# A change to a kernel

A Trainium2 kernel in raw Bass. Each change is traced through the code before it is run; then its result is given, and at the end why.

## The inputs

From the reference program:

~~~python
kernel_name = 'mk_gnn_ffn_d1_gnn_r8_32ab7c'
~~~

The reference program's inputs, by name, type and shape:

~~~text
x: float32 [12500, 256]
src: int32 [212500]
dst: int32 [212500]
L0_gnn_W_layer: float32 [256, 256]
L0_gnn_b_layer: float32 [256]
L0_gnn_w_a1: float32 [1, 256]
L0_gnn_b_a1: float32 [1]
L0_gnn_w_a2: float32 [1, 256]
L0_gnn_b_a2: float32 [1]
L0_ffn_W_gat: float32 [256, 16]
L0_ffn_att_src: float32 [4, 4]
L0_ffn_att_dst: float32 [4, 4]
L0_ffn_b_gat: float32 [16]
L0_ffn_ln_gamma: float32 [16]
L0_ffn_ln_beta: float32 [16]
L0_ffn_W1: float32 [4, 256, 512]
L0_ffn_b1: float32 [4, 512]
L0_ffn_W2: float32 [4, 512, 256]
L0_ffn_b2: float32 [4, 256]
L0_ffn_edge_index: int32 [2, 131072]
~~~

## The kernel

This version passes the check below. Parts that the changes do not touch are left out, as marked.

~~~python
from contextlib import ExitStack, contextmanager
import numpy as np
import concourse.bass as bass
from concourse import mybir
FP32 = mybir.dt.float32
I32 = mybir.dt.int32
ALU = mybir.AluOpType
ACT = mybir.ActivationFunctionType
AX = mybir.AxisListType
P = 128
NODES = 12500
D = 256
TILES = -(-NODES // P)
PADDED = TILES * P
LAST = NODES - (TILES - 1) * P
W = 2048
HEADER_PARTS = 125
HEADERS = NODES // HEADER_PARTS
EXPERTS, HEADS, HID = 4, 4, 512
HE = HEADS * EXPERTS
EPS = 1e-5
BIG = 1e30
TAG = 0x20000000
TAG_FLOAT = float(np.array([TAG], np.int32).view(np.float32)[0])
LOW = (1 << 14) - 1
PAD_ROW = PADDED - 1
GW_IN = 24
ROW = D + 2
U = 16
class Graph:
    def __init__(self, edges, step_unit):
        self.edges = edges
        self.tiles = -(-(edges + NODES) // P)
        self.cols = 16 * -(-self.tiles // 16)
        self.steps = U * -(-(self.tiles + TILES - 1) // U)
        self.jj = -(-(self.cols + TILES) // P)
        self.q = self.jj * P
GNN = Graph(212500, U)
GATE = Graph(131072, U)
class Tally:
    def __init__(self, sem, start=0):
        self.sem, self.base, self.local = sem, start, 0
    def add(self, ins, k=1):
        ins.then_inc(self.sem, k)
        self.local += k
        return self.base + self.local
    @property
    def n(self):
        return self.base + self.local
@contextmanager
def loop(eng, count, *tallies):
    starts = [t.n for t, _ in tallies]
    with eng.Fori(0, count) as i:
        for (t, per), s in zip(tallies, starts):
            t.base, t.local = s + i * per, 0
        yield i
    for (t, per), s in zip(tallies, starts):
        assert t.local == per, (t.local, per)
        t.base, t.local = s + count * per, 0
def halves(v, j):
    x = v.rearrange("p (x b l) -> p x b l", b=2, l=1 << j)
    return x[:, :, 0, :], x[:, :, 1, :]
def turn_buffers():
    c, order = 0, []
    for k in range(1, 11):
        c = (c + k) % 2
    c = (c + 1 + 11) % 2
    for k in range(12, 19):
        c = (c + 1) % 2
        order.append(c)
        c = (c + 1 + (k - 12)) % 2
        order.append(c)
        c = (c + 1 + 10) % 2
    order.append(c)
    return order
def program(nc, a, out, consts):
    ctx = ExitStack()
    with ctx:
        def sb(name, shape, dt=FP32):
            return ctx.enter_context(nc.sbuf_tensor(name, shape, dt))
        def sem(name):
            return ctx.enter_context(nc.semaphore(name))
        def dram(name, shape, dt=FP32):
            return nc.dram_tensor(name, shape, dt, kind="Internal").ap()
        h_table = dram("h_table", (PADDED, ROW))
        stash = dram("stash", (GNN.steps // 8, P, 8, D))
        x1_rows = dram("x1_rows", (PADDED, D))
        xT_tiles = dram("xT_tiles", (TILES, P, 2 * P))
        gate_table = dram("gate_table", (PADDED, GW_IN))
        y_rows = dram("y_rows", (PADDED, EXPERTS * D))
        gnn_blocks = dram("gnn_blocks", (P, GNN.jj), I32)
        gate_blocks = dram("gate_blocks", (P, GATE.jj), I32)
        gate_blocks_f = dram("gate_blocks_f", (1, GATE.q))
        last_steps = dram("last_steps", (TILES, 1), I32)
        R1 = sb("R1", [P, GATE.q * GW_IN])
        WK = sb("WK", [P, 17552])
        FK = sb("FK", [P, GATE.q])
        FI = sb("FI", [P, GATE.q])
        S, E, A = WK[:, 0:4112], WK[:, 4112:11792], WK[:, 11792:17552]
        sort_bufs = [S[:, 0:W], S[:, W:2 * W]]
        spare = E[:, 0:1024]
        XR = R1[:, 0:TILES * D].rearrange("p (t d) -> p t d", d=D)
        ACC = R1[:, 0:TILES * 257].rearrange("p (t d) -> p t d", d=257)
        G = R1[:, :].rearrange("p (q w) -> p q w", w=GW_IN)
        KS = A[:, 0:GNN.q]
        GI, GR = A[:, GNN.q:2 * GNN.q], A[:, 2 * GNN.q:3 * GNN.q]
        ident, iota_row = sb("ident", [P, P]), sb("iota_row", [P, P])
        signs, part_id = sb("signs", [P, 8]), sb("part_id", [P, 1])
        stat = sb("stat", [P, TILES, 2])
        rstd, shift = sb("rstd", [P, TILES]), sb("shift", [P, TILES])
        eps = sb("eps", [P, 1])
        att, att_prod = sb("att", [P, 2, HE]), sb("att_prod", [P, 2, HE])
        gate_w = sb("gate_w", [P, 2, GW_IN])
        idx_slots = sb("idx_slots", [P, U], I32)
        col, row, carry = sb("col", [P, 2]), sb("row", [1, 2 * P]), sb("carry", [1, P + 1])
        ccol = sb("ccol", [P, 1])
        ps = ctx.enter_context(nc.psum_tensor("ps", [P, 8 * 512], FP32))
        nb = A[:, GNN.q:]
        xn = [nb[:, s * 256:(s + 1) * 256] for s in range(2)]
        xT = [nb[:, 512 + s * 256:768 + s * 256] for s in range(2)]
        lin = [nb[:, 1024 + s * 258:1024 + (s + 1) * 258] for s in range(2)]
        w_nat = nb[:, 1540:2052].rearrange("p (k d) -> p k d", k=2)
        wa = nb[:, 2052:2056].rearrange("p (k w) -> p k w", k=2)
        bcol = nb[:, 2056:2058]
        ba = nb[0:1, 2058:2060]
        proj = nb[:, 2400:2916].rearrange("p (k n) -> p k n", k=2)
        bias_row, ones_row = nb[0:1, 2916:3174], nb[0:1, 3400:3528]
        bn = E[:, 1024:1024 + 6 * TILES].rearrange("p (t s) -> p t s", s=6)
        psT = [ps[:, 2048 + s * 512:2048 + s * 512 + 256] for s in range(2)]
        psL = [ps[:, 3072 + s * 512:3072 + s * 512 + 258] for s in range(2)]
        consts_in, w_in = sem("consts_in"), sem("w_in")
        x_in = [sem(f"x_in{c}") for c in range(7)]
        filled, keys_in = sem("filled"), sem("keys_in")
        dve_done, to_turn, turned = sem("dve_done"), sem("to_turn"), sem("turned")
        stat_ready, std_ready = sem("stat_ready"), sem("std_ready")
        prep_turned, prep_copied, proj_ready = sem("prep_turned"), sem("prep_copied"), sem("proj_ready")
        xn_ready, xn_turned, xT_ready = sem("xn_ready"), sem("xn_turned"), sem("xT_ready")
        lin_ready, lin_copied = sem("lin_ready"), sem("lin_copied")
        rows_out = [sem(f"rows_out{s}") for s in range(2)]
        xT_out = [sem(f"xT_out{s}") for s in range(2)]
        stashed = [sem(f"stashed{h}") for h in range(2)]
        rows_in = [sem(f"rows_in{h}") for h in range(4)]
        a_kept = sem("a_kept")
        idx_ready, idx_staged = sem("idx_ready"), sem("idx_staged")
        landed = [sem(f"landed{s}") for s in range(U)]
        rows_kept = sem("rows_kept")
        blocks_ready, blocks_out, blocks_in = sem("blocks_ready"), sem("blocks_out"), sem("blocks_in")
        hot_ready, summed, added = sem("hot_ready"), sem("summed"), sem("added")
        ones_set = sem("ones_set")
        xg_in = [sem(f"xg_in{s}") for s in range(2)]
        xg_last = sem("xg_last")
        xg_used, x1_ready, x1_out = sem("xg_used"), sem("x1_ready"), sem("x1_out")
        gate_w_in, gate_w_ready = sem("gate_w_in"), sem("gate_w_ready")
        weights_in = sem("weights_in")
        xe_in = [sem(f"xe_in{s}") for s in range(2)]
        hid_ready, gelu_done = sem("hid_ready"), sem("gelu_done")
        y_ready, y_copied = sem("y_ready"), sem("y_copied")
        y_out = [sem(f"y_out{s}") for s in range(2)]
        exp_ready, exp_done = sem("exp_ready"), sem("exp_done")
        agg_ready, agg_done = sem("agg_ready"), sem("agg_done")
        gate_in, gates_need = sem("gate_in"), sem("gates_need")
        fin_in = [sem(f"fin_in{s}") for s in range(4)]
        fin_ready = sem("fin_ready")
        fin_out = [sem(f"fin_out{s}") for s in range(4)]
        block = ctx.enter_context(nc.Block())
        NP2 = TILES // 2
        GNN_KEPT = 2 * GNN.steps // U
        GATE_KEPT = 2 * GATE.steps // U
        GNN_HOTS = GNN.steps + 8
        g_scan = [R1[:, i * GNN.q:(i + 1) * GNN.q] for i in range(16)]
        a12 = R1[:, 14 * GNN.q:16 * GNN.q].rearrange("p (q w) -> p q w", w=2)
        f_scan = [WK[:, i * GATE.q:(i + 1) * GATE.q] for i in range(13)]
        first_rows = R1[:, 0:U * ROW].rearrange("p (s w) -> p s w", w=ROW)
        gbuf = [v.rearrange("p (s w) -> p s w", w=257) for v in
                (S[:, 0:U * 257], R1[:, TILES * 257:TILES * 257 + U * 257])]
        hot = E[:, 0:U * P].rearrange("p (s n) -> p s n", n=P)
        blk_row = E[0:1, 2048:2048 + GNN.q]
        gate_slots = WK[:, 16400:16400 + U * GW_IN].rearrange("p (s w) -> p s w", w=GW_IN)
        xin = [E[:, 4096 + s * 1792:4096 + (s + 1) * 1792].rearrange("p (t d) -> p t d", d=D)
               for s in range(2)]
# ... lines 181 to 185 left out
        b2_all = WK[:, 15360:16384].rearrange("p (e d) -> p e d", e=EXPERTS)
        b1_cols = sb("b1_cols", [P, 16])
        keep, block_rows = f_scan[11], f_scan[12]
        last_col, last_row = sb("last_col", [P, 1], I32), sb("last_row", [1, TILES], I32)
        def tiles_of(first, n):
            return WK[:, first:first + TILES * n].rearrange("p (t n) -> p t n", n=n)
# ... lines 192 to 197 left out
        GROUPS = TILES // 2
        @block.sync
        def _(sp):
# ... lines 201 to 204 left out
            def load_keys(rows, cols, parts):
                n = rows.shape[0] // parts
                r, c = (sort_bufs[i].bitcast(I32) for i in range(2))
                sp.dma_start(r[0:parts, 0:n], rows.rearrange("(p c) -> p c", p=parts)).then_inc(keys_in, 16)
                sp.dma_start(c[0:parts, 0:n], cols.rearrange("(p c) -> p c", p=parts)).then_inc(keys_in, 16)
                sp.dma_start(r[0:HEADER_PARTS, n:n + HEADERS], consts["headers"]).then_inc(keys_in, 16)
            load_keys(a["src"], a["dst"], HEADER_PARTS)
            x_tiles = a["x"][0:(TILES - 1) * P, :].rearrange("(t p) d -> p t d", p=P)
            for c in range(7):
                n = 14 if c < 6 else 13
                sp.dma_start(XR[:, 14 * c:14 * c + n, :], x_tiles[:, 14 * c:14 * c + n, :]).then_inc(x_in[c], 16)
            sp.dma_start(XR[0:LAST, TILES - 1, :], a["x"][(TILES - 1) * P:, :]).then_inc(x_in[6], 16)
# ... lines 217 to 225 left out
            def rows(table, width, base, pair):
                for s in range(2):
                    sp.wait_ge(lin_copied, base + pair * 2 + s + 1)
                    sp.dma_start(table[bass.ds((pair * 2 + s) * P, P), :], lin[s][:, 0:width]).then_inc(rows_out[s], 16)
# ... lines 230 to 234 left out
            for w, name in enumerate(("att_src", "att_dst")):
                sp.dma_start(att[:, w, :], a[name].rearrange("h e -> (h e)").partition_broadcast(P)).then_inc(gate_w_in, 16)
            with sp.Fori(0, GNN.steps // U) as i:
                for h in range(2):
                    for s in range(8 * h, 8 * h + 8):
# ... lines 240 to 247 left out
            for h in range(2):
                sp.wait_ge(stashed[h], 16 * (GNN.steps // U))
            def rows_back(n, h):
                sp.dma_start(gbuf[h // 2][:, 8 * (h % 2):8 * (h % 2) + 8, 0:D],
                             stash[bass.ds(n, 1)].rearrange("o p s d -> p (o s) d")).then_inc(rows_in[h], 16)
            for h in range(4):
                rows_back(h, h)
            with sp.Fori(1, GNN.steps // 32) as i:
                for h in range(4):
                    sp.wait_ge(summed, (i - 1) * 32 + 8 * h + 8)
# ... lines 258 to 280 left out
            for s in range(2):
                sp.wait_ge(rows_out[s], 16 * 2 * NP2)
                sp.wait_ge(xT_out[s], 16 * NP2)
            for k in range(2):
                sp.dma_start(w1[:, k, :].rearrange("p (e f) -> p e f", e=EXPERTS),
                             a["W1"].rearrange("e (k p) f -> k p e f", p=P)[k]).then_inc(weights_in, 16)
            sp.dma_start(w2, a["W2"].rearrange("e f d -> (e f) d").rearrange("(c p) d -> p c d", p=P)).then_inc(weights_in, 16)
            sp.dma_start(b1_cols[:, :], a["b1"].rearrange("e f -> (e f)").rearrange("(c p) -> p c", p=P),
                         allow_slow_non_contiguous=True).then_inc(weights_in, 16)
            sp.dma_start(b2_all.rearrange("p e d -> p (e d)"),
                         a["b2"].rearrange("e d -> (e d)").partition_broadcast(P)).then_inc(weights_in, 16)
            def load_xe(g, s):
                sp.dma_start(xe[:, s].rearrange("p t k n -> p t (k n)"),
                             xT_tiles[bass.ds(g * 2, 2), :, :].rearrange("t p n -> p t n")).then_inc(xe_in[s], 16)
            def store_y(g, s):
                sp.dma_start(y_rows[bass.ds(g * 2 * P, 2 * P), :].rearrange("(t p) n -> p t n", p=P),
                             ystage[:, s].rearrange("p t e d -> p t (e d)")).then_inc(y_out[s], 16)
            load_xe(0, 0)
            load_xe(1, 1)
            def next_group(g, s, load):
                sp.wait_ge(y_copied, (g + 1) * EXPERTS)
                store_y(g, s)
                if load:
                    load_xe(g + 2, s)
            with sp.Fori(0, GROUPS // 2 - 1) as i:
                for s in range(2):
                    next_group(i * 2 + s, s, True)
            next_group(GROUPS - 3, 0, True)
            next_group(GROUPS - 2, 1, False)
            next_group(GROUPS - 1, 0, False)
            sp.wait_ge(blocks_ready, 2)
            sp.dma_start(gate_blocks, f_scan[11][:, 0:GATE.jj].bitcast(I32)).then_inc(gate_in, 16)
            sp.wait_ge(gate_in, 16)
            sp.dma_start(f_scan[12][0:1, :].bitcast(I32), gate_blocks.rearrange("p (o j) -> o (p j)", o=1)).then_inc(gate_in, 16)
            sp.wait_ge(blocks_ready, 3)
            sp.dma_start(gate_blocks_f, f_scan[11][0:1, :]).then_inc(gate_in, 16)
            sp.wait_ge(gate_in, 48)
            sp.wait_ge(blocks_ready, 4)
            sp.dma_start(block_rows, gate_blocks_f[0, :].partition_broadcast(P)).then_inc(gate_in, 16)
            sp.wait_ge(blocks_ready, 5)
            for ap_, name in ((gat_bias, "b_gat"), (gamma, "ln_gamma"), (beta, "ln_beta")):
                sp.dma_start(ap_, a[name].partition_broadcast(P)).then_inc(gates_need, 16)
            sp.dma_start(last_steps, last_col[0:TILES, :],
                         allow_slow_non_contiguous=True).then_inc(gate_in, 16)
            sp.wait_ge(gate_in, 80)
            sp.dma_start(last_row[:, :], last_steps.rearrange("t o -> o t"),
                         allow_slow_non_contiguous=True).then_inc(gate_in, 16)
            for s in range(2):
                sp.wait_ge(y_out[s], 16 * (GROUPS // 2 + (1 - s)))
            sp.wait_ge(blocks_ready, 6)
            def load_mix(t, s):
                sp.dma_start(yin[:, s, :], y_rows[bass.ds(t * P, P), :]).then_inc(fin_in[s], 16)
                sp.dma_start(x1in[:, s, :], x1_rows[bass.ds(t * P, P), :]).then_inc(fin_in[s], 16)
            for s in range(4):
                load_mix(s, s)
            with sp.Fori(0, 23) as i:
                for s in range(4):
                    sp.wait_ge(fin_out[s], 16 * (i + 1))
                    load_mix(4 * i + 4 + s, s)
            for s in range(2):
                sp.wait_ge(fin_out[s], 16 * 24)
                load_mix(96 + s, s)
        @block.gpsimd
        def _(pool):
            r, c = (sort_bufs[i].bitcast(I32) for i in range(2))
            pool.memset(r, PAD_ROW).then_inc(filled, 1)
            pool.memset(c, 1).then_inc(filled, 1)
            pool.wait_ge(filled, 2)
            pool.memset(c[0:HEADER_PARTS, 1700:1700 + HEADERS], 0).then_inc(filled, 1)
            pool.memset(XR[:, TILES - 1, :], 0.0).then_inc(filled, 1)
            staged = Tally(idx_staged, 2 * GNN.steps // U)
            held = pool.alloc_register("held")
            pool.reg_mov(held, 0)
            def hold():
                pool.reg_add(held, held, 1)
            kept = Tally(rows_kept)
            slots_used = [0]
            def gather(s, table, dest):
                pool.indirect_dma_start(dest, None, table,
                                        bass.IndirectOffsetOnAxis(ap=idx_slots[:, s:s + 1], axis=0)
                                        ).then_inc(landed[s], 16)
            def gather_resident(g, table, idx, slot, dest):
                turns = g.steps // U
                base = slots_used[0]
                def keep(i, h):
                    for s in range(8 * h, 8 * h + 8):
                        pool.wait_ge(landed[s], (i + 1 + base) * 16)
                    return kept.add(pool.tensor_copy(dest(i, h), slot(h)))
                def stage(i, h):
                    pool.wait_ge(idx_staged, staged.add(pool.tensor_copy(
                        idx_slots[:, 8 * h:8 * h + 8], idx[:, bass.ds(i * U + 8 * h, 8)])))
                    hold()
                    for s in range(8 * h, 8 * h + 8):
                        gather(s, table, slot(h)[:, s - 8 * h] if len(slot(h).shape) == 3 else slot(h)[:, s - 8 * h:s - 8 * h + 1])
                for h in range(2):
                    stage(0, h)
                with loop(pool, turns - 1, (staged, 2), (kept, 2)) as i:
                    for h in range(2):
                        pool.wait_ge(rows_kept, keep(i, h))
                        stage(i + 1, h)
                for h in range(2):
                    keep(turns - 1, h)
                slots_used[0] += turns
            for s in range(2):
                pool.wait_ge(rows_out[s], 16 * NP2)
            def first_half(i, h, first):
                pool.wait_ge(idx_staged, 2 * i + h + 1)
                if not first:
                    pool.wait_ge(stashed[h], i * 16)
                    pool.wait_ge(a_kept, 2 * i + h - 1)
                hold()
                for s in range(8 * h, 8 * h + 8):
                    gather(s, h_table, first_rows[:, s, :])
            for h in range(2):
                first_half(0, h, True)
            with pool.Fori(1, GNN.steps // U) as i:
                for h in range(2):
                    first_half(i, h, False)
            slots_used[0] += GNN.steps // U
            for s in range(2):
                pool.wait_ge(rows_out[s], 16 * 2 * NP2)
            pool.wait_ge(x1_out, 16 * 7)
            pool.wait_ge(xn_ready, 2 * TILES)
            pool.memset(R1[:, GATE.steps * GW_IN:], 0.0)
            gather_resident(GATE, gate_table, FI.bitcast(I32),
                            lambda h: gate_slots[:, 8 * h:8 * h + 8, :],
                            lambda i, h: G[:, bass.ds(i * U + 8 * h, 8), :])
        @block.scalar
        def _(act):
            act.wait_ge(stat_ready, 1)
            act.activation(rstd[:, :], stat[:, :, 1], ACT.Sqrt, bias=eps[:, :]).then_inc(std_ready, 1)
            for k in range(4):
                act.wait_ge(prep_turned, 4)
                act.copy(proj[:, k % 2, (k // 2) * P:(k // 2 + 1) * P], ps[:, 2048 + k * P:2048 + (k + 1) * P]).then_inc(prep_copied, 1)
            act.wait_ge(prep_turned, 5)
            for kd in range(2):
                act.copy(proj[:, kd, D:D + 2], ps[:, 2560 + 2 * kd:2562 + 2 * kd]).then_inc(prep_copied, 1)
            act.copy(bias_row[0:1, D:D + 2], ps[0:1, 3072:3074]).then_inc(prep_copied, 1)
            def node_linear(phase, src):
                base, width = phase * TILES, (258, GW_IN)[phase]
                act.wait_ge(std_ready, 2 + 2 * phase)
                def pair(i, first):
                    for s in range(2):
                        t = i * 2 + s
                        if not first:
                            act.wait_ge(xn_turned, base + t - 1)
                        act.activation(xn[s], src(t), ACT.Identity, bias=shift[:, bass.ds(t, 1)],
                                       scale=rstd[:, bass.ds(t, 1)]).then_inc(xn_ready, 1)
                    for s in range(2):
                        t = i * 2 + s
                        act.wait_ge(xn_turned, base + t + 1)
                        if not first:
                            act.wait_ge(lin_ready, base + t - 1)
                            if phase:
                                act.wait_ge(xT_out[s], i * 16)
                        act.copy(xT[s], psT[s]).then_inc(xT_ready, 1)
                    for s in range(2):
                        t = i * 2 + s
                        act.wait_ge(lin_ready, base + t + 1)
                        if not first:
                            act.wait_ge(rows_out[s], (phase * NP2 + i) * 16)
                        act.copy(lin[s][:, 0:width], psL[s][:, 0:width]).then_inc(lin_copied, 1)
                pair(0, True)
                with act.Fori(1, NP2) as i:
                    pair(i, False)
            node_linear(0, lambda t: XR[:, bass.ds(t, 1), :].rearrange("p o d -> p (o d)"))
            act.wait_ge(idx_ready, 1)
            def stage(i, h):
                act.copy(idx_slots[:, 8 * h:8 * h + 8], GI.bitcast(I32)[:, bass.ds(i * U + 8 * h, 8)]).then_inc(idx_staged, 1)
            def keep_a(i, h):
                for s in range(8 * h, 8 * h + 8):
                    act.wait_ge(landed[s], (i + 1) * 16)
                act.copy(a12[:, bass.ds(i * U + 8 * h, 8), :], first_rows[:, 8 * h:8 * h + 8, D:ROW]).then_inc(a_kept, 1)
            for h in range(2):
                stage(0, h)
            with act.Fori(0, GNN.steps // U - 1) as i:
                for h in range(2):
                    keep_a(i, h)
                    stage(i + 1, h)
            for h in range(2):
                keep_a(GNN.steps // U - 1, h)
            act.wait_ge(exp_ready, 1)
            act.activation(g_scan[12], g_scan[11], ACT.Exp).then_inc(exp_done, 1)
# ... lines 464 to 468 left out
            def gelu(n, e, first):
                if not first:
                    act.wait_ge(y_ready, n - 1)
                for f in range(4):
                    act.wait_ge(hid_ready, n * 4 + (f | 1) + 1)
                    act.activation(hidT[:, e % 2, f, :], ps[:, (e % 2) * 1024 + f * 256:(e % 2) * 1024 + (f + 1) * 256],
                                   ACT.Gelu, bias=b1_cols[:, 4 * e + f:4 * e + f + 1]).then_inc(gelu_done, 1)
# ... lines 476 to 483 left out
            def keep_sums(i):
                act.wait_ge(agg_ready, (i + 1) * U)
                act.copy(G[:, bass.ds(i * U, U), 0:20],
                         ps[:, 0:U * 20].rearrange("p (s w) -> p s w", w=20)).then_inc(agg_done, 1)
            with act.Fori(0, GATE.steps // U) as i:
                keep_sums(i)
            act.wait_ge(exp_ready, 6)
# ... lines 491 to 493 left out
            def store(t, s, rows=P):
                act.wait_ge(fin_ready, t + 1)
                o = out[bass.ds(t * P, P), :] if rows == P else out[(TILES - 1) * P:, :]
                act.dma_start(o, mixed[0:rows, s, :]).then_inc(fin_out[s], 16)
            with act.Fori(0, 24) as i:
# ... lines 499 to 502 left out
            for s in range(4):
                act.wait_ge(fin_out[s], 16 * (25 if s < 2 else 24))
        @block.vector
        def _(dve):
            done, ask = Tally(dve_done), Tally(to_turn)
            def link(ins, tally=None):
                tally = tally or done
                dve.wait_ge(tally.sem, tally.add(ins))
            back = [0]
            def answer(n=1):
                back[0] += n
                dve.wait_ge(turned, back[0])
# ... lines 515 to 518 left out
            for c in range(7):
                dve.wait_ge(x_in[c], 16 if c < 6 else 32)
                with loop(dve, 2, (done, 7)) as i:
                    for s in range(7):
# ... lines 523 to 526 left out
            def statistics():
                mean, var_ = stat[:, :, 0], stat[:, :, 1]
                link(dve.tensor_tensor(var_, bn[:, :, 1], bn[:, :, 4], ALU.subtract))
                link(dve.tensor_tensor(mean, bn[:, :, 1], bn[:, :, 4], ALU.add))
                link(dve.tensor_scalar(mean, mean, 0.5, None, ALU.mult))
                link(dve.tensor_tensor(var_, var_, var_, ALU.mult))
                link(dve.tensor_tensor(bn[:, :, 2], bn[:, :, 2], bn[:, :, 5], ALU.add))
                link(dve.tensor_scalar(bn[:, :, 2], bn[:, :, 2], 1.0 / D, None, ALU.mult))
                link(dve.scalar_tensor_tensor(var_, var_, 0.25, bn[:, :, 2], ALU.mult, ALU.add))
            def scales(std_count):
                dve.wait_ge(std_ready, std_count)
                link(dve.reciprocal(rstd[:, :], rstd[:, :]))
                dve.scalar_tensor_tensor(shift[:, :], stat[:, :, 0], -1.0, rstd[:, :], ALU.mult, ALU.mult).then_inc(std_ready, 1)
# ... lines 540 to 545 left out
            def sort(g):
                cur = [0]
                n = g.edges // (HEADER_PARTS if g is GNN else P)
                parts = HEADER_PARTS if g is GNN else P
                r, c = (sort_bufs[i].bitcast(I32) for i in range(2))
                link(dve.tensor_scalar(c[0:parts, 0:n], c[0:parts, 0:n], 1, None, ALU.add))
                link(dve.tensor_scalar(r, r, 14, TAG, ALU.logical_shift_left, ALU.bitwise_or))
                link(dve.tensor_tensor(r, r, c, ALU.bitwise_or))
                def stage(j, tally=None):
                    (lo, hi), (olo, ohi) = halves(sort_bufs[cur[0]], j), halves(sort_bufs[1 - cur[0]], j)
                    done.add(dve.tensor_tensor(olo, lo, hi, ALU.min))
                    link(dve.tensor_tensor(ohi, lo, hi, ALU.max), tally)
                    cur[0] = 1 - cur[0]
                def directed_stage(j, k):
                    split = dict(d=2, m=1 << (k - 1 - j), b=2, l=1 << j)
                    va, vb = (sort_bufs[x].rearrange("p (h d m b l) -> p h d m b l", **split)
                              for x in (cur[0], 1 - cur[0]))
                    for d in range(2):
                        lo, hi = va[:, :, d, :, 0, :], va[:, :, d, :, 1, :]
                        done.add(dve.tensor_tensor(vb[:, :, d, :, d, :], lo, hi, ALU.min))
                        done.add(dve.tensor_tensor(vb[:, :, d, :, 1 - d, :], lo, hi, ALU.max))
                    dve.wait_ge(dve_done, done.n)
                    cur[0] = 1 - cur[0]
                def flip(k, tally=None):
                    link(dve.tensor_scalar(sort_bufs[1 - cur[0]], sort_bufs[cur[0]], signs[:, k - 11:k - 10],
                                           None, ALU.mult), tally)
                    cur[0] = 1 - cur[0]
# ... lines 573 to 578 left out
                for k in range(12, 19):
                    flip(k, ask)
                    m = k - 12
                    for h in range(2):
# ... lines 583 to 587 left out
                        done.add(dve.tensor_tensor(olo, lo, sv, ALU.min))
                        link(dve.tensor_tensor(ohi, lo, sv, ALU.max), ask if m == 0 and h else None)
                    cur[0] = 1 - cur[0]
                    for mm in range(m - 1, -1, -1):
                        stage(mm, None if mm else ask)
                    answer(2)
                    o = sort_bufs[1 - cur[0]]
# ... lines 595 to 598 left out
                    for j in range(9, -1, -1):
                        stage(j, ask if k == 18 and j == 0 else None)
                answer(2)
            def spread(g, keys):
# ... lines 603 to 608 left out
                for bit in range(6, -1, -1):
                    by = 1 << bit
                    mask, moving = bufs[0], bufs[1]
                    at = 2 if at != 2 else 3
                    new = bufs[at]
                    link(dve.tensor_scalar(mask, cu, 31 - 21 - bit, 31, ALU.logical_shift_left, ALU.arith_shift_right))
                    link(dve.tensor_tensor(moving, cu, mask, ALU.bitwise_and))
                    link(dve.tensor_tensor(new, cu, moving, ALU.bitwise_xor))
                    o = new if bit else keys.bitcast(I32)
                    if not bit:
                        link(dve.tensor_copy(o[:, 0:by], new[:, 0:by]))
                    link(dve.tensor_tensor(o[:, by:], new[:, by:], moving[:, :-by], ALU.bitwise_or))
# ... lines 621 to 625 left out
            def gather_index(g, keys, dest, scratch, last):
                k_int = keys.bitcast(I32)
                e0, e1, e2 = (scratch[:, i * g.q:(i + 1) * g.q].bitcast(I32) for i in range(3))
                link(dve.tensor_scalar(e0, k_int, LOW, None, ALU.bitwise_and))
                link(dve.tensor_scalar(e1, k_int, 14, LOW, ALU.logical_shift_right, ALU.bitwise_and))
                link(dve.tensor_scalar(e2, e0, 0, None, ALU.is_equal))
                link(dve.tensor_scalar(e1, e1, 1, None, ALU.add))
                link(dve.tensor_tensor(e1, e1, e2, ALU.mult))
                link(dve.tensor_tensor(e0, e0, e1, ALU.add))
                last(dve.tensor_scalar(dest.bitcast(I32), e0, -1, 0, ALU.add, ALU.max))
            for s in range(2):
                dve.wait_ge(rows_out[s], 16 * NP2)
            gather_index(GNN, KS, GI, E, lambda ins: ins.then_inc(idx_ready, 1))
            link(dve.memset(a12[:, GNN.steps:, :], 0.0))
            r, c = (sort_bufs[i].bitcast(I32) for i in range(2))
            link(dve.memset(r, PAD_ROW))
            link(dve.memset(c, 1))
            dve.memset(c[0:HEADER_PARTS, 1024:1024 + HEADERS], 0).then_inc(filled, 4)
            dve.wait_ge(filled, 8)
            dve.wait_ge(keys_in, 96)
            sort(GATE)
            spread(GATE, FK[:, :])
            gather_index(GATE, FK[:, :], FI[:, :], E, link)
            dve.wait_ge(gate_w_in, 48)
            for w in range(2):
                link(dve.tensor_tensor(att_prod[:, :, :], gate_w[:, :, 0:HE], att[:, w:w + 1, :].broadcast_to([P, 2, HE]), ALU.mult))
                link(dve.tensor_reduce(gate_w[:, :, HE + 4 * w:HE + 4 * w + 4],
                                       att_prod[:, :, :].rearrange("p k (h e) -> p k h e", e=EXPERTS), AX.X, ALU.add))
            dve.engine_nop().then_inc(gate_w_ready, 1)
            def to_scan(g, dest, source=None):
                answer()
                link(dve.tensor_copy(dest, ps[:, 0:g.q]))
            def seg_scan(res, d0, d1, op0, op1, neutral, reverse=False):
                v = (lambda z: z[:, ::-1]) if reverse else (lambda z: z)
                end = 0 if reverse else res.shape[1] - 1
                link(dve.tensor_tensor_scan(v(res), v(d0), v(d1), neutral, op0, op1))
                link(dve.tensor_reduce(col[:, 1:2], d0, AX.X, ALU.min))
                link(dve.tensor_copy(col[:, 0:1], res[:, end:end + 1]), ask)
                answer()
                link(dve.tensor_copy(row[:, :], ps[0:1, 0:2 * P]))
                start = P if reverse else 0
                link(dve.memset(carry[0:1, start:start + 1], neutral))
                o = carry[0:1, 0:P] if reverse else carry[0:1, 1:P + 1]
                link(dve.tensor_tensor_scan(v(o), v(row[:, P:2 * P]), v(row[:, 0:P]), neutral, op0, op1), ask)
                answer()
                link(dve.tensor_copy(ccol[:, :], ps[:, 0:1]))
                link(dve.tensor_tensor_scan(v(res), v(d0), v(d1), ccol[:, :], op0, op1))
            def next_first(dest, flags, after):
                n = flags.shape[1]
                link(dve.tensor_scalar(dest[:, 0:n - 1], flags[:, 1:n], -BIG, None, ALU.mult))
                link(dve.tensor_copy(col[:, 0:1], flags[:, 0:1]), ask)
                answer()
                link(dve.memset(carry[0:1, P - 1:P], after))
                link(dve.tensor_copy(carry[0:1, 0:P - 1], ps[0:1, 1:P]), ask)
                answer()
                link(dve.tensor_scalar(dest[:, n - 1:n], ps[:, 0:1], -BIG, None, ALU.mult))
            def block_of_steps(g, keys_f, dest, tmp):
                link(dve.tensor_reduce(tmp[:, 0:g.jj], keys_f.rearrange("p (j n) -> p j n", n=P), AX.X, ALU.max))
                link(dve.tensor_scalar(tmp[:, 0:g.jj].bitcast(I32), tmp[:, 0:g.jj].bitcast(I32), 21, 127,
                                       ALU.logical_shift_right, ALU.bitwise_and))
                dve.tensor_scalar(dest[:, 0:g.jj].bitcast(I32), tmp[:, 0:g.jj].bitcast(I32), TILES - 1, None,
                                  ALU.min).then_inc(blocks_ready, 1)
            def marks_of(g, kf, tmp, head, edge, reset, nhead, reset_next):
                link(dve.tensor_scalar(tmp.bitcast(I32), kf.bitcast(I32), TAG | LOW, None, ALU.bitwise_and))
                link(dve.tensor_scalar(head, tmp, TAG_FLOAT, None, ALU.is_equal))
                link(dve.tensor_scalar(edge, tmp, TAG_FLOAT, None, ALU.is_gt if g is GNN else ALU.is_ge))
                link(dve.tensor_scalar(reset, head, -BIG, None, ALU.mult))
                link(dve.tensor_scalar(nhead, head, -1.0, 1.0, ALU.mult, ALU.add))
                next_first(reset_next, head, 1.0)
            KF, HD, ED, RS, RN, NH, VF, VF2, V2, MF, MB, T1, T2 = g_scan[0:13]
            dve.wait_ge(a_kept, GNN_KEPT)
            for h in range(2):
                dve.wait_ge(stashed[h], 16 * (GNN.steps // U))
            link(dve.engine_nop(), ask)
            to_scan(GNN, KF)
            marks_of(GNN, KF, T1, HD, ED, RS, NH, RN)
            block_of_steps(GNN, KF, MF, MB)
            link(dve.tensor_scalar(T1.bitcast(I32), KS.bitcast(I32), 14, 127, ALU.logical_shift_right, ALU.bitwise_and))
            link(dve.tensor_copy(GR, T1.bitcast(I32)))
            for v in gbuf:
                link(dve.memset(v[:, :, D], 1.0)) if v is gbuf[0] else None
            dve.wait_ge(blocks_out, 16)
            link(dve.engine_nop(), ask)
            to_scan(GNN, VF)
            link(dve.engine_nop(), ask)
            to_scan(GNN, VF2)
            def attention(slope, head_v, edge, reset, nhead, reset_next, a_dst_in, a_src_in,
                          adst, v2, mf, mb, t1, out_exp, count):
                link(dve.tensor_tensor(t1, head_v, a_dst_in, ALU.mult))
                seg_scan(adst, nhead, t1, ALU.mult, ALU.add, 0.0)
                link(dve.tensor_scalar(v2, edge, 1.0, BIG, ALU.subtract, ALU.mult))
                link(dve.tensor_tensor(t1, a_src_in, edge, ALU.mult))
                link(dve.tensor_tensor(v2, v2, t1, ALU.add))
                seg_scan(mf, reset, v2, ALU.add, ALU.max, -BIG)
                seg_scan(mb, reset_next, mf, ALU.add, ALU.max, -BIG, reverse=True)
                link(dve.tensor_tensor(mb, mb, adst, ALU.add))
                link(dve.scalar_tensor_tensor(mf, mb, slope, mb, ALU.mult, ALU.max))
                link(dve.tensor_tensor(v2, v2, adst, ALU.add))
                link(dve.scalar_tensor_tensor(mb, v2, slope, v2, ALU.mult, ALU.max))
                dve.tensor_tensor(t1, mb, mf, ALU.subtract).then_inc(exp_ready, 1)
                dve.wait_ge(exp_done, count)
                link(dve.tensor_tensor(out_exp, out_exp, edge, ALU.mult), ask)
            attention(0.01, HD, ED, RS, NH, RN, VF, VF2, VF, V2, MF, MB, T1, T2, 1)
            answer()
            link(dve.tensor_copy(KS.rearrange("p (k j) -> p j k", j=GNN.jj),
                                 ps[:, 0:GNN.q].rearrange("p (j k) -> p j k", k=P)))
            link(dve.memset(gbuf[1][:, :, D], 1.0))
            dve.engine_nop().then_inc(ones_set, 1)
            link(dve.memset(R1[:, 0:TILES * 257], 0.0))
            hots, adds = Tally(hot_ready), Tally(added)
            adds.add(dve.memset(col[:, 0:1], 0.0), 8)
            dve.wait_ge(blocks_in, 16)
            def one_hots(half_first, h, weights=True):
                for s in range(8 * h, 8 * h + 8):
                    q = half_first + s - 8 * h
                    hots.add(dve.tensor_scalar(hot[:, s, :], iota_row[:, :], GR[:, bass.ds(q, 1)],
                                               KS[:, bass.ds(q, 1)], ALU.is_equal, ALU.mult))
            one_hots(0, 0)
            turns = GNN.steps // U
            with loop(dve, turns, (hots, U), (adds, U)) as i:
                _, blocks = nc.values_load_multi_w_load_instructions(
                    blk_row.bitcast(I32)[0:1, bass.ds(i * U, U)],
                    engines=[mybir.EngineType.DVE], min_val=0, max_val=TILES - 1,
                    skip_runtime_bounds_check_because="block_of_steps masks and clamps each to 0..TILES - 1")
                for h in range(2):
                    one_hots(i * U + 8 * (h + 1), 1 - h)
                    for s in range(8):
                        b = blocks[8 * h + s]
                        dve.wait_ge(summed, i * U + 8 * h + s + 1)
                        target = R1[:, bass.ds(b * 257, 257)]
                        dve.wait_ge(added, adds.add(dve.tensor_tensor(
                            target, target, ps[:, s * 512:s * 512 + 257], ALU.add)))
            rden = E[:, 3970:3970 + TILES]
            link(dve.tensor_scalar(rden, ACC[:, :, D], 1e-30, None, ALU.max))
            link(dve.reciprocal(rden, rden))
            used = Tally(xg_used)
            def residual(i, s):
                dve.wait_ge(xg_in[s], (i + 1) * 16)
                tiles = [14 * i + 7 * s + z for z in range(7)]
                x1 = [ACC[:, bass.ds(t, 1), 0:D].rearrange("p o d -> p (o d)") for t in tiles]
                for z, t in enumerate(tiles):
                    done.add(dve.scalar_tensor_tensor(x1[z], x1[z], rden[:, bass.ds(t, 1)], xin[s][:, z, :], ALU.mult, ALU.add))
                dve.wait_ge(dve_done, done.n)
                used.add(dve.memset(col[:, 0:1], 0.0))
                for z, t in enumerate(tiles):
                    done.add(dve.bn_stats(bn[:, bass.ds(t, 1), :].rearrange("p o s -> p (o s)"), x1[z]))
# ... lines 772 to 783 left out
            def y_copy(n, e, s):
                dve.wait_ge(y_ready, n + 1)
                ys.add(dve.tensor_tensor(ystage[:, s, :, e, :],
                                         ps[:, 2048 + e * 512:2560 + e * 512].rearrange("p (t d) -> p t d", t=2),
                                         b2_all[:, e:e + 1, :].broadcast_to([P, 2, D]), ALU.add))
# ... lines 789 to 817 left out
            for hd in range(HEADS):
# ... lines 819 to 823 left out
                link(dve.tensor_copy(G[:, :, HE + hd].rearrange("p (k j) -> p j k", j=GATE.jj),
                                     ps[:, 0:GATE.q].rearrange("p (j k) -> p j k", k=P)),
                     ask if hd < HEADS - 1 else None)
            for hd in range(HEADS):
                part = G[:, :, hd * 4:hd * 4 + 4]
                link(dve.tensor_tensor(part, part, G[:, :, HE + hd:HE + hd + 1].broadcast_to([P, GATE.q, 4]), ALU.mult))
            dve.engine_nop().then_inc(blocks_ready, 1)
            dve.wait_ge(gate_in, 64)
            n = GATE.steps
            link(dve.memset(keep[:, 0:1], 0.0))
            link(dve.tensor_tensor(keep[:, 1:n], block_rows[:, 1:n], block_rows[:, 0:n - 1], ALU.is_equal))
# ... lines 835 to 840 left out
            def plain_hots(i, h):
                for s in range(8 * h, 8 * h + 8):
                    hots2.add(dve.tensor_scalar(hot[:, s, :], iota_row[:, :], FK[:, bass.ds(i * U + s, 1)],
                                                None, ALU.is_equal))
            plain_hots(0, 0)
            plain_hots(0, 1)
            with loop(dve, GATE.steps // U - 1, (hots2, U)) as i:
                for h in range(2):
                    dve.wait_ge(agg_ready, i * U + 8 * h + 8)
                    plain_hots(i + 1, h)
            dve.wait_ge(agg_done, GATE.steps // U)
            for w in range(20):
                ch = G[:, 0:GATE.steps, w]
                link(dve.tensor_tensor_scan(ch, keep[:, 0:GATE.steps], ch, 0.0, ALU.mult, ALU.add))
            dve.wait_ge(gate_in, 96)
            with loop(dve, TILES // 7, (done, 7)) as i:
                _, lasts = nc.values_load_multi_w_load_instructions(
                    last_row[0:1, bass.ds(i * 7, 7)], engines=[mybir.EngineType.DVE],
                    min_val=0, max_val=GATE.steps - 1)
                for s in range(7):
                    done.add(dve.tensor_copy(sums[:, bass.ds((i * 7 + s), 1), :].rearrange("p o w -> p (o w)"),
# ... lines 862 to 869 left out
            def per_score(v):
                return v.rearrange("p (o n) -> p o n", o=1).broadcast_to([P, TILES, HE])
# ... lines 872 to 904 left out
            def mix(t, s, n):
                dve.wait_ge(fin_in[s], 32 * n)
                for e in range(EXPERTS):
                    o = dve.scalar_tensor_tensor(mixed[:, s, :], yin[:, s, e * D:(e + 1) * D],
                                                 gates[:, bass.ds(t, 1), e:e + 1].rearrange("p o e -> p (o e)"),
                                                 x1in[:, s, :] if e == 0 else mixed[:, s, :], ALU.mult, ALU.add)
                    if e < EXPERTS - 1:
                        link(o)
                    else:
                        fins.add(o)
            with loop(dve, 24, (done, 12), (fins, 4)) as i:
# ... lines 916 to 920 left out
        def _(pe):
            asked = [0]
            def asked_for():
                asked[0] += 1
                pe.wait_ge(to_turn, asked[0])
# ... lines 926 to 940 left out
            def node_linear(phase):
                base, width = phase * TILES, (258, GW_IN)[phase]
                weights = (proj, gate_w)[phase]
                def pair(i, first):
                    for s in range(2):
                        t = i * 2 + s
                        pe.wait_ge(xn_ready, base + t + 1)
                        if not first:
                            pe.wait_ge(xT_ready, base + t - 1)
                        for k in range(2):
                            ins = pe.transpose(psT[s][:, k * P:(k + 1) * P], xn[s][:, k * P:(k + 1) * P], ident[:, :])
                        ins.then_inc(xn_turned, 1)
                    for s in range(2):
                        t = i * 2 + s
                        pe.wait_ge(xT_ready, base + t + 1)
                        if not first:
                            pe.wait_ge(lin_copied, base + t - 1)
                        for k in range(2):
# ... lines 959 to 967 left out
            def sort_turns():
                for c in turn_buffers():
                    asked_for()
                    for i in range(16):
                        ins = pe.transpose(ps[:, i * P:(i + 1) * P], sort_bufs[c][:, i * P:(i + 1) * P], ident[:, :])
                        if i in (7, 15):
                            ins.then_inc(turned, 1)
            def turn(source, g):
                asked_for()
                v = source.rearrange("p (k j) -> p j k", j=g.jj)
                for j in range(g.jj):
                    ins = pe.transpose(ps[:, j * P:(j + 1) * P], v[:, j, :], ident[:, :])
                ins.then_inc(turned, 1)
            def turn_back(source, g):
                asked_for()
                for j in range(g.jj):
                    ins = pe.transpose(ps[:, j * P:(j + 1) * P], source[:, j * P:(j + 1) * P], ident[:, :])
                ins.then_inc(turned, 1)
            def carries():
                asked_for()
                pe.transpose(ps[0:1, 0:P], col[:, 0:1], ident[:, :])
                pe.transpose(ps[0:1, P:2 * P], col[:, 1:2], ident[:, :]).then_inc(turned, 1)
            def carry_back(first):
                asked_for()
                pe.transpose(ps[:, 0:1], carry[0:1, first:first + P], ident[0:1, 0:1]).then_inc(turned, 1)
            def first_flags():
                asked_for()
                pe.transpose(ps[0:1, 0:P], col[:, 0:1], ident[:, :]).then_inc(turned, 1)
                carry_back(0)
            def attention_turns():
                carries(); carry_back(0)
                carries(); carry_back(0)
                carries(); carry_back(1)
# ... lines 1001 to 1007 left out
            turn_back(g_scan[12], GNN)
            with pe.Fori(0, GNN.steps // 32) as i:
                for s in range(32):
                    q = i * 32 + s
# ... lines 1012 to 1014 left out
                    pe.wait_ge(added, q + 1)
                    pe.matmul(ps[:, (s % 8) * 512:(s % 8) * 512 + 257], hot[:, s % U, :], gbuf[s // U][:, s % U, :],
                              start=True, stop=True).then_inc(summed, 1)
            pe.wait_ge(gate_w_ready, 1)
            pe.wait_ge(added, GNN.steps + 8)
            node_linear(1)
            pe.wait_ge(weights_in, 16 * 5)
            pe.wait_ge(lin_copied, 2 * TILES)
            def hidden(n, e, s, first):
                for f in range(4):
                    if not first:
                        pe.wait_ge(gelu_done, (n - 2) * 4 + (f | 1) + 1)
                    for k in range(2):
                        ins = pe.matmul(ps[:, (e % 2) * 1024 + f * 256:(e % 2) * 1024 + (f + 1) * 256],
                                        w1[:, k, e * HID + f * P:e * HID + (f + 1) * P],
                                        xe[:, s, :, k, :], start=k == 0, stop=k == 1)
                    ins.then_inc(hid_ready, 1)
            def outputs(n, e, first):
                pe.wait_ge(gelu_done, (n + 1) * 4)
                if not first:
                    pe.wait_ge(y_copied, n - 3)
                for t in range(2):
                    for f in range(4):
                        ins = pe.matmul(ps[:, 2048 + e * 512 + t * 256:2048 + e * 512 + (t + 1) * 256],
                                        hidT[:, e % 2, f, t * P:(t + 1) * P], w2[:, 4 * e + f, :],
                                        start=f == 0, stop=f == 3)
                ins.then_inc(y_ready, 1)
            def group(g, s, first_group, i=None):
                for e in range(EXPERTS):
                    n = g * EXPERTS + e
                    if e < EXPERTS - 1:
                        hidden(n + 1, e + 1, s, first_group and e + 1 < 2)
                    elif i is not None:
                        pe.wait_ge(xe_in[1 - s], 16 * (i + 1 + s))
                        hidden(n + 1, 0, 1 - s, False)
                    outputs(n, e, first_group)
# ... lines 1051 to 1060 left out
            for hd in range(HEADS):
# ... lines 1062 to 1064 left out
                turn_back(f_scan[10], GATE)
            with pe.Fori(0, GATE.steps // U) as i:
                for s in range(U):
                    pe.wait_ge(hot_ready, GNN_HOTS + i * U + s + 1)
# ... lines 1069 to 1073 left out
def shape_constants():
    part = np.arange(P)
    def sign(k):
        return np.where((part >> (k - 11)) & 1, -1.0, 1.0)
    signs = np.stack([sign(11)] + [sign(k) * sign(k - 1) for k in range(12, 19)], axis=1)
    return {
        "ident": np.eye(P, dtype=np.float32),
        "iota_row": np.tile(part.astype(np.float32), (P, 1)),
        "signs": signs.astype(np.float32),
        "part_id": part.astype(np.float32)[:, None],
        "headers": np.arange(NODES, dtype=np.int32).reshape(HEADER_PARTS, HEADERS),
    }
def kernel(**inputs):
# ... lines 1087 to 1090 left out
    for full, array in inputs.items():
# ... lines 1092 to 1094 left out
        a[name] = nc.dram_tensor(f"in_{name}", array.shape, mybir.dt.from_np(array.dtype), kind="ExternalInput").ap()
    for name, array in shape_constants().items():
        arrays[f"const_{name}"] = array
        consts[name] = nc.dram_tensor(f"const_{name}", array.shape, mybir.dt.from_np(array.dtype),
                                      kind="ExternalInput").ap()
    out = nc.dram_tensor("out", (NODES, D), FP32, kind="ExternalOutput").ap()
# ... lines 1101 to 1103 left out
~~~

## The check

Each version is built for the chip and then run in the instruction-level simulator with its race detector on. The run must end, and the outputs must be finite and agree with the reference within bounds. A version can fail by a data race, a semaphore race, a deadlock, NaN or inf, wrong values, a read of memory that it has not written, or a refusal by the build. The simulator fills memory that was never written with NaN and refuses most reads of bytes that still belong to an earlier tile.

## Change 1, to the kernel above

~~~diff
--- before.py
+++ after.py
@@ -112,6 +112,7 @@
         att, att_prod = sb("att", [P, 2, HE]), sb("att_prod", [P, 2, HE])
         gate_w = sb("gate_w", [P, 2, GW_IN])
         idx_slots = sb("idx_slots", [P, U], I32)
+        waited = sb("waited", [P, 1])
         col, row, carry = sb("col", [P, 2]), sb("row", [1, 2 * P]), sb("carry", [1, P + 1])
         ccol = sb("ccol", [P, 1])
         ps = ctx.enter_context(nc.psum_tensor("ps", [P, 8 * 512], FP32))
@@ -343,16 +344,15 @@
         @block.gpsimd
         def _(pool):
             r, c = (sort_bufs[i].bitcast(I32) for i in range(2))
+            pool.memset(waited[:, :], 0.0)
             pool.memset(r, PAD_ROW).then_inc(filled, 1)
             pool.memset(c, 1).then_inc(filled, 1)
             pool.wait_ge(filled, 2)
             pool.memset(c[0:HEADER_PARTS, 1700:1700 + HEADERS], 0).then_inc(filled, 1)
             pool.memset(XR[:, TILES - 1, :], 0.0).then_inc(filled, 1)
             staged = Tally(idx_staged, 2 * GNN.steps // U)
-            held = pool.alloc_register("held")
-            pool.reg_mov(held, 0)
             def hold():
-                pool.reg_add(held, held, 1)
+                pool.tensor_tensor(waited[:, :], waited[:, :], waited[:, :], ALU.add)
             kept = Tally(rows_kept)
             slots_used = [0]
             def gather(s, table, dest):
@@ -702,8 +702,7 @@
             block_of_steps(GNN, KF, MF, MB)
             link(dve.tensor_scalar(T1.bitcast(I32), KS.bitcast(I32), 14, 127, ALU.logical_shift_right, ALU.bitwise_and))
             link(dve.tensor_copy(GR, T1.bitcast(I32)))
-            for v in gbuf:
-                link(dve.memset(v[:, :, D], 1.0)) if v is gbuf[0] else None
+            link(dve.memset(gbuf[0][:, :, D], 1.0))
             dve.wait_ge(blocks_out, 16)
             link(dve.engine_nop(), ask)
             to_scan(GNN, VF)
~~~

### Trace

1. Hunks in order.
   - Hunk 1 adds SBUF `waited`, [P, 1] FP32, 4 bytes per partition.
   - Hunk 2 adds `pool.memset(waited[:, :], 0.0)` as the first GpSimd instruction, with no increment. It removes the register `held`, and `hold()` becomes `pool.tensor_tensor(waited, waited, waited, ALU.add)`, also with no increment.
   - Hunk 3 replaces the loop over `gbuf` by one `link(dve.memset(gbuf[0][:, :, D], 1.0))`.

2. Hunk 3: does the DVE stream change? In `for v in gbuf: link(...) if v is gbuf[0] else None` the call runs only for the first element. `gbuf[1]` gets its ones later, by `link(dve.memset(gbuf[1][:, :, D], 1.0))`. The new line emits the same single memset with the same `dve_done` increment and wait. The Tally counts are equal and the question closes.

3. Hunk 1: legality. GpSimd may read and write SBUF; both inputs and the output are one [128, 1] fp32 tensor and no PSUM is involved. The name `waited` has its own allocation, and no printed line outside hunk 2 uses it. `waited` holds 4 bytes per partition, so a space sum is skipped.

4. First write and values. The memset writes all 128 partitions before any `hold()` in program order. 0.0 + 0.0 stays 0.0 for any number of trips, so there is no growth to infinity, and no output reads `waited`. If a read came early, its bytes could be unwritten, which makes the ordering of that read matter.

5. Memset to first hold: is it ordered? After the memset come `pool.memset(r, PAD_ROW).then_inc(filled, 1)`, `pool.memset(c, 1).then_inc(filled, 1)` and `pool.wait_ge(filled, 2)`. The `waited` memset itself increments nothing, but the wait needs the completion of two later GpSimd instructions. The Trainium skill describes the GpSimd queue as strict FIFO per Q7, and each core works on its own 16 partitions, so the memset is finished by then. The count on `filled` stays 4 from GpSimd (r, c, headers, XR), then +4 from DVE, as `dve.wait_ge(filled, 8)` expects.

6. Hold to hold, first trips. `first_half(0, 0, True)` runs `pool.wait_ge(idx_staged, 1)`, `hold()`, then eight gathers incrementing `landed[0..7]`. `first_half(0, 1, True)` runs `pool.wait_ge(idx_staged, 2)`, then `hold()`. The second add reads and writes the bytes the first add wrote. Which wait between them names completion of the first? `idx_staged` reaches 2 from ACT's `stage(0, 0)` and `stage(0, 1)`, copies of `GI` that wait on nothing from GpSimd's add. The gathers' increments are not awaited by GpSimd here. So no semaphore carries the first add's completion to the second.

7. Can queue order stand in? The Trainium skill's GPSIMD page says completion gates only whatever waits on the instruction's semaphore and does not hold back the next instruction. Its stale-read hazard concerns partitions written by a different core; here core k owns the same 16 partitions both times, so a stale value on the chip is not established. The detector asks for an ordering edge between accesses, however, and the surrounding GpSimd stream supplies one for overlapping bytes of the same partitions: `pool.wait_ge(filled, 2)` stands before the second memset into `c`. The new adds have none.

8. Middle trip, i = 5, h = 0: waits are `idx_staged` 11, `stashed[0]` 80, `a_kept` 9, then the add. `a_kept` 9 comes from ACT after the `landed` increments of the i = 4, h = 0 gathers. Those gathers were issued before the add of i = 4, h = 1, which precedes the i = 5 add directly, so `a_kept` 9 does not cover that add. The last trip, i = GNN.steps // U - 1, has the same shape. Each h = 1 add likewise follows its h = 0 add without a covering wait.

9. Resident gather. In `stage`, `pool.wait_ge(idx_staged, staged.add(pool.tensor_copy(...)))` precedes `hold()`. That copy follows the earlier hold in the GpSimd queue, so its completion covers the earlier add, as in step 5. The Tally `staged` is untouched because hold adds nothing to it, so these places close.

10. Hang and removed register. The register add had no semaphore, and the new add waits on nothing. No wait target changes, so no deadlock appears.

11. Weighing. Values, counts, space and legality close. What remains is the unsignalled read-modify-write of `waited` between successive holds in `first_half`, first met at (0, 0) to (0, 1) and present on every schedule. The forecast is a reported data race on `waited`; the remaining doubt is whether GpSimd's own queue order counts as ordering for same-core partitions.

Verdict before the run: it fails with a data race (chance of passing: 25 in 100).

### Result

The version failed with a data race.

~~~text
RaceCondition: Single-core race (core 0)
READ(waited) without proper synchronization with prior op WRITE(waited) which is Pool instruction #11, but this READ is only synchronized with Pool instructions through #9.
Prior Instruction I-498 :  PL TensorTensor wait:S[idx_staged]>=1 out=[dt.float32@waited_set:[[1, 128], [1, 1]]] in=[dt.float32@waited_set:[[1, 128], [1, 1]], dt.float32@waited_set:[[1, 128], [1, 1]]] op=AluOpType.add 
Current Instruction I-524 :  PL TensorTensor wait:S[idx_staged]>=2 out=[dt.float32@waited_set:[[1, 128], [1, 1]]] in=[dt.float32@waited_set:[[1, 128], [1, 1]], dt.float32@waited_set:[[1, 128], [1, 1]]] op=AluOpType.add 
~~~

## Trying a fix

Step 6 found it: Pool instruction #11, I-498, is the add of `first_half(0, 0, True)` behind `idx_staged` 1; I-524, behind `idx_staged` 2, reads its `waited`. ACT's copies supply that wait, so GpSimd is synchronized only through #9. Step 8 names the later trips.

~~~diff
--- before.py
+++ after.py
@@ -146,4 +146,5 @@
         landed = [sem(f"landed{s}") for s in range(U)]
         rows_kept = sem("rows_kept")
+        hold_done = sem("hold_done")
         blocks_ready, blocks_out, blocks_in = sem("blocks_ready"), sem("blocks_out"), sem("blocks_in")
         hot_ready, summed, added = sem("hot_ready"), sem("summed"), sem("added")
@@ -345,5 +346,5 @@
         def _(pool):
             r, c = (sort_bufs[i].bitcast(I32) for i in range(2))
-            pool.memset(waited[:, :], 0.0)
+            pool.memset(waited[:, :], 0.0).then_inc(hold_done, 1)
             pool.memset(r, PAD_ROW).then_inc(filled, 1)
             pool.memset(c, 1).then_inc(filled, 1)
@@ -353,5 +354,5 @@
             staged = Tally(idx_staged, 2 * GNN.steps // U)
             def hold():
-                pool.tensor_tensor(waited[:, :], waited[:, :], waited[:, :], ALU.add)
+                return pool.tensor_tensor(waited[:, :], waited[:, :], waited[:, :], ALU.add)
             kept = Tally(rows_kept)
             slots_used = [0]
@@ -385,9 +386,10 @@
                 pool.wait_ge(rows_out[s], 16 * NP2)
             def first_half(i, h, first):
+                pool.wait_ge(hold_done, 2 * i + h + 1)
                 pool.wait_ge(idx_staged, 2 * i + h + 1)
                 if not first:
                     pool.wait_ge(stashed[h], i * 16)
                     pool.wait_ge(a_kept, 2 * i + h - 1)
-                hold()
+                hold().then_inc(hold_done, 1)
                 for s in range(8 * h, 8 * h + 8):
                     gather(s, h_table, first_rows[:, s, :])
~~~

Before hold (i, h), `hold_done` counts the memset and 2 * i + h earlier adds, exactly the awaited value, so every add in `first_half` follows its predecessor's completion. The resident holds stay behind their awaited `idx_staged` copy. The new risks are one more semaphore and a second fault after I-524: a gather whose index wait now sits on a compute instruction. The gathers between the two adds drew no report, which weighs for a pass. Chance of passing: 85 in 100.

The patched version passed the check.

The run confirms that the awaited `hold_done` chain clears the report and that the resident holds need no count; the patched version was not run on a chip. For the check it cures the fault: I-524 now waits for I-498's completion. It keeps the change's Pool add and gives up queueing an add before its predecessor completes. The third hunk passed only with the rest.

## Why change 1 failed

The deciding rule is in the message's words "only synchronized with Pool instructions through": a Pool access to bytes that an earlier Pool instruction wrote needs a completion that reaches back to that write. Pool queue order alone is no edge.

Before the change, `pool.reg_add(held, held, 1)` touched no SBUF bytes, so successive holds shared nothing for the rule to cover.

A stale read would also return 0.0, as the `filled` wait covers the memset.

On a chip. Only the checker objects to this; by the code and the pages no harm to the result on a chip follows (not run).

The trace in hindsight. The forecast was right, by the right cause. Step 6 decided it, with the very pair that the message prints. Step 8's numbers recount correctly for i = 5, h = 0: 11, 80 and 9, with `a_kept` 9 coming from the (4, 0) gathers.

Step 7's statement of what the detector asks for was unproved when written; the message confirms it and settles the doubt left in step 11. The last sentence of step 7 is too broad: it holds for successive adds in `first_half`, while the resident adds have the wait that step 9 names. Step 9 is supported by the patched version, which leaves the add in `stage` behind the wait on its own copy and passes. Step 10's words that the new add waits on nothing do not hold for the built instructions: the message prints `wait:S[idx_staged]>=1` on the add itself. No wait target changed, so its finding on deadlock is not touched by this. Step 8 also touches left-out lines: the stores that feed `stashed` are not printed, so its later trips are not fully shown, but the forecast needs only the pair in step 6.

To carry over. When a GpSimd instruction comes to access SBUF bytes that an earlier GpSimd compute instruction wrote, as when a register bump becomes an SBUF read-modify-write, look between the two for an explicit drain or a wait fed by the completion of the earlier one, or of a GpSimd compute instruction (not a gather) queued after it, directly or through another engine. A wait fed only by an engine that waited on no such completion gives the race detector no edge.
